# A change to a kernel

A Trainium2 kernel in Tile for eight cores. Each change is traced through the code before it is run; then its result is given, and at the end why.

## The inputs

From the reference program:

~~~python
kernel_name = 'mk_decoder_postln_d1_seqx_r8_bb1ab0'
~~~

The reference program's inputs, by name, type and shape, before any split over the cores:

~~~text
x: bfloat16 [128, 64, 128]
ctx_1024: bfloat16 [128, 64, 128]
L0_attn_norm_scale: bfloat16 [128]
L0_attn_in_w: bfloat16 [128, 512]
L0_attn_in_b: bfloat16 [512]
L0_attn_conv_w: bfloat16 [4, 256]
L0_attn_conv_b: bfloat16 [256]
L0_attn_xproj_w: bfloat16 [256, 96]
L0_attn_dt_w: bfloat16 [64, 256]
L0_attn_dt_b: bfloat16 [256]
L0_attn_A_log: bfloat16 [256, 16]
L0_attn_D: bfloat16 [256]
L0_attn_out_w: bfloat16 [256, 128]
L0_attn_out_b: bfloat16 [128]
L0_xattn_Wq: bfloat16 [128, 128]
L0_xattn_bq: bfloat16 [128]
L0_xattn_Wk: bfloat16 [128, 128]
L0_xattn_bk: bfloat16 [128]
L0_xattn_Wv: bfloat16 [128, 128]
L0_xattn_bv: bfloat16 [128]
L0_xattn_Wo: bfloat16 [128, 128]
L0_xattn_bo: bfloat16 [128]
L0_ffn_w_router: bfloat16 [8, 128]
L0_ffn_wg: bfloat16 [8, 128, 176]
L0_ffn_wu: bfloat16 [8, 128, 176]
L0_ffn_wd: bfloat16 [8, 176, 128]
L0_ffn_wg_s: bfloat16 [128, 176]
L0_ffn_wu_s: bfloat16 [128, 176]
L0_ffn_wd_s: bfloat16 [176, 128]
~~~

## The kernel

This version passes the check below.

~~~python
import ml_dtypes
import numpy as np
import concourse.bass as bass
from concourse import mybir
BF = mybir.dt.bfloat16
F16 = mybir.dt.float16
F32 = mybir.dt.float32
ACT = mybir.ActivationFunctionType
OP = mybir.AluOpType
AX = mybir.AxisListType
T = 64
P = "L0_attn_"
X = "L0_xattn_"
M = "L0_ffn_"
def input_shard_spec():
    ax = ("core_a", "core_b", "hbm")
    return {"x": (ax, None, None), "ctx_1024": (ax, None, None)}
def _consts():
    p = np.arange(128)
    parts = {}
    parts["ident"] = np.eye(128)
    parts["maskb"] = -(p[:, None] % 8 == np.arange(8)[None]).astype(np.float32)
    parts["id64"] = (p[:, None] % 64 == np.arange(64)[None]).astype(np.float32)
    parts["nblk"] = -(p[:, None] // 64 == p[None] // 64).astype(np.float32)
    parts["maskc"] = (p[:, None] // 16 == np.arange(8)[None]).astype(np.float32)
    s0 = np.zeros((128, 128))
    s0[0] = 1
    parts["sel0"] = s0
    ind = np.zeros((128, T, 8))
    for k in range(4):
        ind[k, max(0, 3 - k):] = 1
    ind[32] = 1
    parts["ind"] = ind.reshape(128, -1)
    se = np.zeros((128, 8, 128))
    for e in range(8):
        se[e, e] = 1
    parts["sele"] = se.reshape(128, -1)
    out = []
    for names in (("ident", "maskc", "sel0", "ind", "sele"), ("ident", "maskb", "id64", "nblk")):
        off, cols, o = {}, [], 0
        for k in names:
            off[k] = (o, parts[k].shape[1])
            o += parts[k].shape[1]
            cols.append(parts[k])
        out.append((np.concatenate(cols, 1), off))
    return out
def kernel(tc, ins, outs):
    nc = tc.nc
    out = outs[0]
    V, S, G, PE = nc.vector, nc.scalar, nc.gpsimd, nc.tensor
    x_d, ctx_d = ins["x"], ins["ctx_1024"]
    (arr, off), (arrb, offb) = _consts()
    table = nc.inline_tensor(arr.astype(np.float16))
    tableb = nc.inline_tensor(arrb.astype(ml_dtypes.bfloat16))
    TN = "h (p j) d -> p h j d"
    with tc.sbuf_pool(name="w", bufs=1) as wp, tc.sbuf_pool(name="a", bufs=1) as ap_, \
            tc.psum_pool(name="ps", bufs=1) as pp, \
            tc.tile_pool(name="dr", bufs=1, space=bass.MemoryType.DRAM) as dp, \
            nc.allow_non_contiguous_dma(reason="small per-partition vectors"):
        def W(shape, dt, name):
            return wp.tile(shape, dt, name=name, tag=name)
        def PS(shape=(128, 512), dt=F32, tag="ar"):
            return pp.tile(list(shape), dt, name="ps_" + tag, tag=tag, bufs=1 if tag[0] == "y" else 2)
        def BIG(shape, dt, name):
            return ap_.tile(shape, dt, name=name, tag=name[:3], bufs=3)
        def T2(shape, dt, name):
            return ap_.tile(shape, dt, name=name, tag="t2k", bufs=5)
        def SM(shape, name, bufs=2):
            return ap_.tile(shape, F32, name=name, tag=name, bufs=bufs)
        dma = nc.sync.dma_start
        dma2 = nc.scalar.dma_start
        cst = W([128, arr.shape[1]], F16, "cst")
        cstb = W([128, arrb.shape[1]], BF, "cstb")
        def C(name):
            o, n = off[name]
            return cst[:, o:o + n]
        def CB(name):
            o, n = offb[name]
            return cstb[:, o:o + n]
        def flat(t):
            return t.rearrange("p a c -> p (a c)")
        xt = W([128, 2, 4, 128], BF, "xt")
        dma(out=xt[:], in_=x_d[:, :, :].rearrange("(h b) t d -> h (b t) d", h=2).rearrange(TN, j=4))
        c1 = off["ident"][1] + off["maskc"][1]
        c2 = c1 + off["sel0"][1] + off["ind"][1]
        dma2(out=cst[:, 0:c1], in_=table[:, 0:c1])
        in_w = T2([128, 512], BF, "in_w")
        dma(out=in_w[:], in_=ins[P + "in_w"][:, :])
        nsc = W([128, 1], BF, "nsc")
        dma(out=nsc[:], in_=ins[P + "norm_scale"][:].rearrange("(p o) -> p o", o=1))
        cwb = T2([128, 4, 256], BF, "cwb")
        dma(out=cwb[:], in_=ins[P + "conv_w"][:, :].rearrange("k i -> (k i)").partition_broadcast(128).rearrange("p (k i) -> p k i", k=4))
        cw4 = W([4, 256], BF, "cw4")
        G.dma_start(out=cw4[:], in_=ins[P + "conv_w"][:, :])
        ib4 = W([4, 256], BF, "ib4")
        G.dma_start(out=ib4[:], in_=ins[P + "in_b"][0:256].partition_broadcast(4))
        bias_r = W([1, 512], BF, "bias_r")
        G.dma_start(out=bias_r[0:1, 0:256], in_=ins[P + "conv_b"][:].rearrange("(o i) -> o i", o=1))
        G.dma_start(out=bias_r[0:1, 256:512], in_=ins[P + "in_b"][256:512].rearrange("(o i) -> o i", o=1))
        dma(out=cst[:, c1:c2], in_=table[:, c1:c2])
        dma(out=cstb[:], in_=tableb[:, :])
        al = W([128, 256], BF, "al")
        dma(out=al[:], in_=ins[P + "A_log"][:, :].rearrange("(l g) n -> l (g n)", l=16).unsqueeze(1).to_broadcast([16, 8, 256]))
        xw = W([128, 2, 96], BF, "xw")
        dma(out=xw[:], in_=ins[P + "xproj_w"][:, :].rearrange("(p k) c -> p k c", k=2))
        dtw = W([97, 256], BF, "dtw")
        V.memset(dtw[64:96], 0.0)
        dma(out=dtw[0:64], in_=ins[P + "dt_w"][:, :])
        dma(out=dtw[96:97], in_=ins[P + "dt_b"][:].rearrange("(o i) -> o i", o=1))
        Dv = W([128, 2], BF, "Dv")
        dma(out=Dv[:], in_=ins[P + "D"][:].rearrange("(p k) -> p k", k=2))
        ow = W([128, 2, 128], BF, "ow")
        dma(out=ow[:], in_=ins[P + "out_w"][:, :].rearrange("(p k) c -> p k c", k=2))
        brow = W([128, 3, 4, 128], BF, "brow")
        G.memset(brow[:], 0.0)
        for k, nme in enumerate((P + "out_b", X + "bo", X + "bv")):
            dma(out=brow[0:1, k], in_=ins[nme][:].partition_broadcast(4).rearrange("(o a) c -> o a c", o=1))
        wr4 = W([128, 4, 128], BF, "wr4")
        for k, nme in enumerate(("Wq", "Wk", "Wv", "Wo")):
            dma(out=wr4[:, k], in_=ins[X + nme][:, :])
        bqk = W([128, 2], BF, "bqk")
        for k, nme in enumerate(("bq", "bk")):
            dma(out=bqk[:, k:k + 1], in_=ins[X + nme][:].rearrange("(p o) -> p o", o=1))
        ct = W([128, 2, 4, 128], BF, "ct")
        dma(out=ct[:], in_=ctx_d[:, :, :].rearrange("(h b) t d -> h (b t) d", h=2).rearrange(TN, j=4))
        dma(out=cst[:, c2:], in_=table[:, c2:])
        wrt = W([8, 128], BF, "wrt")
        dma(out=wrt[:], in_=ins[M + "w_router"][:, :])
        biasw = W([128, 512], F16, "biasw")
        Dz = [[W([128, 8, 16, 64], F16, f"Dz{h}{w}") for w in range(2)] for h in range(2)]
        Kz = [t[0] for t in Dz]
        def late(h, o, n):
            return Dz[h][1][:].rearrange("p a b c -> p (a b c)")[:, o:o + n].bitcast(BF)
        mo = [0]
        def moe_w(n):
            o = mo[0]
            mo[0] += n * 128
            return late(0, o, n * 128).rearrange("p (a c) -> p a c", c=128)
        mh = W([128, 8], F32, "mh")
        V.memset(mh[:], -0.5)
        def rstd(dst, var, eps):
            n = var.shape[-1]
            tmp = SM([128, n], "rs_t%d" % n)
            V.tensor_scalar(tmp[:], var, eps, None, OP.add)
            G.tensor_tensor(dst, tmp[:], mh[:, :n], OP.pow)
        st = [dict(), dict()]
        G.memzero(biasw[:].bitcast(mybir.dt.uint32))
        for w in range(2):
            for h in range(2):
                G.memzero(Dz[h][w][:].rearrange("p a b c -> p (a b c)").bitcast(mybir.dt.uint32))
        def rms(h):
            sq = T2([128, 4, 128], F32, "sq")
            for j in range(4):
                V.scalar_tensor_tensor(out=sq[:, j], in0=xt[:, h, j], scalar=1.0 / 128, in1=xt[:, h, j],
                                       op0=OP.mult, op1=OP.mult, accum_out=ss[:, h * 4 + j:h * 4 + j + 1])
        pwu = PS(tag="s1")
        for k in range(9):
            PE.matmul(pwu[:], xt[:, 0, 0], flat(xt[:, 0]), start=True, stop=True)
        ss = W([128, 8], F32, "ss")
        rms(0)
        rms(1)
        rs = W([128, 8], F32, "rs")
        V.tensor_scalar(ss[:], ss[:], 1e-6, None, OP.add)
        S.sqrt(rs[:], ss[:])
        V.reciprocal(rs[:], rs[:])
        nscf = W([128, 1], F32, "nscf")
        V.tensor_copy(nscf[:], nsc[:])
        w1 = T2([128, 512], F32, "w1")
        V.tensor_scalar(w1[:], in_w[:], nscf[:, 0:1], None, OP.mult)
        wc = W([128, 4, 256], F16, "wc")
        for k in range(4):
            V.tensor_tensor(wc[:, k], w1[:, 0:256], cwb[:, k], OP.mult)
        wgt = W([128, 256], F16, "wgt")
        V.tensor_copy(wgt[:], w1[:, 256:512])
        V.tensor_tensor(biasw[0:4, 0:256], cw4[:], ib4[:], OP.mult)
        V.tensor_copy(biasw[32:33, :], bias_r[:])
        def pre1(h):
            d = st[h]
            xn = ap_.tile([128, 4, 128], F16, name="xn", tag="tA", bufs=2)
            pt = PS((128, 512), F16, f"y{h}")
            for j in range(4):
                V.tensor_scalar(xn[:, j], xt[:, h, j], rs[:, h * 4 + j:h * 4 + j + 1], None, OP.mult)
                PE.transpose(pt[:, j * 128:(j + 1) * 128], xn[:, j], C("ident"))
            xnT = W([128, 24 + 512], F16, f"xnT{h}")
            V.memset(xnT[:, 0:24], 0.0)
            S.copy(xnT[:, 24:].rearrange("p (tq j b) -> p j b tq", j=4, b=8), pt[:].rearrange("p (j b tq) -> p j b tq", j=4, b=8))
            conv = W([128, 2, 512], F16, f"conv{h}")
            gate = W([128, 2, 512], F16, f"gate{h}")
            for k in range(2):
                pc = PS(tag="ar")
                for q in range(4):
                    PE.matmul(pc[:], wc[:, q, k::2], xnT[:, 8 * q:8 * q + 512], start=(q == 0), stop=False)
                PE.matmul(pc[:], biasw[:, k:256:2], C("ind"), start=False, stop=True)
                S.activation(conv[:, k], pc[:], ACT.Silu)
            d.update(conv=conv, gate=gate, xnT=xnT)
        def pre1g(h):
            d = st[h]
            for k in range(2):
                pg = PS(tag="ar")
                PE.matmul(pg[:], wgt[:, k::2], d["xnT"][:, 24:], start=True, stop=False)
                PE.matmul(pg[:], biasw[:, 256 + k::2], C("ind"), start=False, stop=True)
                S.activation(d["gate"][:, k], pg[:], ACT.Silu)
        def pre2(h):
            d = st[h]
            conv = d["conv"]
            px = PS((96, 512), tag=f"s{h}")
            for k in range(2):
                PE.matmul(px[:], xw[:, k], conv[:, k], start=(k == 0), stop=(k == 1))
            xp = W([97, 512], F16, f"xp{h}")
            V.memset(xp[96:97], 1.0)
            S.copy(xp[0:96], px[:])
            dT = T2([128, 2, 512], F16, "dT")
            scr = d["scr"] = dp.tile([128, 16, 2, 32], F16, name=f"scr{h}", tag=f"scr{h}")
            for k in range(2):
                pd = PS(tag=f"s{h}")
                PE.matmul(pd[:], dtw[:, k::2], xp[:].rearrange("p (w t b) -> p w b t", w=2, b=8), start=True, stop=True)
                S.activation(dT[:, k], pd[:], ACT.Softplus)
                dma(out=scr[:, :, k, :], in_=dT[:, k].rearrange("p (b t) -> p b t", t=32))
            d["dT"] = dT
        def load_dz(h, w):
            src = st[h]["scr"][:, w * 8:(w + 1) * 8].rearrange("(l a) b c t -> l b a (c t)", l=16)
            for l in range(16):
                (dma if w or l % 8 in (0, 1, 3, 5, 6) else G.dma_start)(out=Dz[h][w][l * 8:l * 8 + 8, :, l, :], in_=src[l])
        def pre3a(h):
            d = st[h]
            conv = d["conv"]
            pb = PS((128, 4, 32), tag=f"y{h}")
            for j in range(4):
                for k in range(2):
                    PE.matmul(pb[:, j], conv[:, k, j * 128:(j + 1) * 128], xw[:, k, 64:96], start=(j == 0 and k == 0),
                              stop=(j == 3 and k == 1), skip_group_check=True)
            bc = W([128, 4, 32], F16, f"bc{h}")
            V.tensor_copy(bc[:], pb[:])
            pc = PS(tag="ar")
            for k in range(2):
                PE.matmul(pc[:], xwc[:, k].rearrange("p b n -> p (b n)"), conv[:, k], start=(k == 0), stop=(k == 1))
            Cz = W([128, 64, 8], F16, f"Cz{h}")
            V.tensor_tensor(Cz[:], pc[:].rearrange("p (t b) -> p t b", b=8),
                            C("maskc").unsqueeze(1).to_broadcast([128, 64, 8]), OP.mult)
            d.update(Cz=Cz, bc=bc, Bz=[])
        def pre3(h):
            d = st[h]
            conv = d["conv"]
            uT = T2([128, 2, 512], F16, "uT")
            for k in range(2):
                V.tensor_tensor(uT[:, k].rearrange("p (w t b) -> p w t b", w=2, b=8), conv[:, k].rearrange("p (w t b) -> p w t b", w=2, b=8),
                                d["dT"][:, k].rearrange("p (w b t) -> p w t b", w=2, b=8), OP.mult)
            u = W([128, 4, 256], F16, f"u{h}")
            pu = PS((128, 1024), F16, f"y{h}")
            for j in range(4):
                for k in range(2):
                    PE.transpose(pu[:, j * 256 + k * 128: j * 256 + (k + 1) * 128], uT[:, k, j * 128:(j + 1) * 128], C("ident"))
            S.copy(u[:].rearrange("p j i -> p (j i)"), pu[:])
            d.update(u=u)
        def bz(h, j):
            d = st[h]
            t = ap_.tile([128, 128, 16], F16, name="Bz", tag="Bz", bufs=4)
            d["Bz"].append(t)
            for q in range(2):
                (V if j == 0 else G).tensor_tensor(
                    t[:, q * 64:(q + 1) * 64], C("ident")[:, q * 64:(q + 1) * 64].unsqueeze(2).to_broadcast([128, 64, 16]),
                    d["bc"][:, j, 0:16].unsqueeze(1).to_broadcast([128, 64, 16]), OP.mult)
        def mkucb(h):
            d = st[h]
            cbm = SM([128, 4, 16], "cbm")
            V.tensor_tensor(cbm[:], d["bc"][:, :, 0:16], d["bc"][:, :, 16:32], OP.mult)
            cb = SM([128, 4], "cb")
            V.tensor_reduce(cb[:], cbm[:], AX.X, OP.add)
            ucb = W([128, 4, 256], F16, f"ucb{h}")
            for j in range(4):
                V.tensor_scalar(ucb[:, j], d["u"][:, j], cb[:, j:j + 1], None, OP.mult)
            d["ucb"] = ucb
            d["ssm"] = W([128, 2, 512], F16, f"ssm{h}")
        CH = [(8 * c, 8) for c in range(8)]
        def dA_at(h, t):
            for c, (t0, n) in enumerate(CH):
                if t < t0 + n:
                    return st[h]["dA"][c][:, t - t0]
        def argexp(h, c):
            d = st[h]
            t0, n = CH[c]
            dA = BIG([128, 8, 256], F16, f"dA{h}_{c}")
            d.setdefault("dA", []).append(dA)
            for g2 in range(4):
                k, a0 = g2 // 2, g2 % 2 * 4
                tt = k * 32 + t0 % 32
                pa = PS(tag="ar")
                for q in range(4):
                    a = a0 + q
                    PE.matmul(pa[:, q * 128:(q + 1) * 128], Az[:, a * 2 + k].rearrange("p b n -> p (b n)"),
                              Dz[h][t0 // 32][:, a, :, tt:tt + n], start=(q == 0), stop=(q == 3), skip_group_check=True)
                S.activation(dA[:].rearrange("p t (k l a) -> p k a l t", k=2, l=16)[:, k, a0:a0 + 4],
                             pa[:].rearrange("p (a l t) -> p a l t", a=4, l=16), ACT.Exp)
                yield
        def rec_dbx(h, t):
            d = st[h]
            s = PS((128, 256), F32, f"s{h}")
            j, tl = t // 16, t % 16
            PE.matmul(s[:], d["Bz"][j][:, tl * 8:tl * 8 + 8, :].rearrange("p b n -> p (b n)"), d["u"][:, j], start=True, stop=(t == 0))
            d["s", t] = s
        def rec_step(h, t):
            d = st[h]
            if t < T - 1:
                if t == 0:
                    rec_dbx(h, 0)
                s = d.pop(("s", t))
                if t > 0:
                    PE.matmul(s[:], C("ident"), dA_at(h, t), start=False, stop=True)
                if t + 1 < T - 1:
                    rec_dbx(h, t + 1)
                sl = dA_at(h, t + 1)
                V.tensor_tensor(sl, s[:], sl, OP.mult)
            c, tl = t // 16, t % 16
            if tl == 0:
                py = d["py"] = PS((128, 2, 128), tag=f"y{h}")
                for k in range(2):
                    PE.matmul(py[:, k], dD[:, k], d["conv"][:, k, c * 128:(c + 1) * 128], start=(k == 0), stop=False, skip_group_check=True)
            py = d["py"]
            if tl == 8:
                for k in range(2):
                    PE.matmul(py[:, k], d["ucb"][:, c, k * 128:(k + 1) * 128], C("ident"), start=False, stop=False, skip_group_check=True)
            if t > 0:
                for k in range(2):
                    PE.matmul(py[:, k, tl * 8:tl * 8 + 8], dA_at(h, t)[:, k * 128:(k + 1) * 128], d["Cz"][:, t],
                              start=False, stop=(tl == 15 and k == 1), skip_group_check=True)
            if tl == 15:
                V.tensor_tensor(d["ssm"][:].rearrange("p k (b t) -> p k t b", b=8)[:, :, c * 16:(c + 1) * 16],
                                py[:].rearrange("p k (t b) -> p k t b", b=8),
                                d["gate"][:, :, c * 128:(c + 1) * 128].rearrange("p k (t b) -> p k t b", b=8), OP.mult)
        wT = W([128, 4, 128], BF, "wT")
        Vb = W([128, 8, 16, 2, 9], F16, "Vb")
        kT = T2([128, 16, 64], F16, "kT")
        def kv():
            pw = PS((128, 512), BF, "ar")
            for k in range(4):
                PE.transpose(pw[:, k * 128:(k + 1) * 128], wr4[:, k], CB("ident"))
            S.copy(wT[:].rearrange("p a c -> p (a c)"), pw[:])
            yield
            for h in range(2):
                pt = PS((128, 512), BF, "ar")
                for j in range(4):
                    PE.transpose(pt[:, j * 128:(j + 1) * 128], ct[:, h, j], CB("ident"))
                ctT = ap_.tile([128, 512], BF, name="ctT", tag="tA", bufs=2)
                S.copy(ctT[:].rearrange("p (q j) -> p j q", j=4), pt[:].rearrange("p (j q) -> p j q", j=4))
                yield
                pk = PS(tag="ar")
                PE.matmul(pk[:], wT[:, 1], ctT[:], start=True, stop=True)
                S.activation(kT[:, h * 8:(h + 1) * 8].rearrange("p b k -> p (b k)"), pk[:], ACT.Identity, bias=bqkf[:, 1:2])
                yield
                pv = PS((128, 4, 128), tag="ar")
                PE.matmul(pv[:].rearrange("p a c -> p (a c)"), C("sel0"), brow[:, 2].rearrange("p a c -> p (a c)"), start=True, stop=False, skip_group_check=True)
                for j in range(4):
                    PE.matmul(pv[:, j], ctT[:, j * 128:(j + 1) * 128], wT[:, 2], start=False, stop=(j == 3), skip_group_check=True)
                for b2 in range(2):
                    sl = slice(b2 * 64, (b2 + 1) * 64)
                    S.copy(Vb[sl, h * 4:(h + 1) * 4, :, b2, 0:8], pv[sl].rearrange("p j (a e) -> p j a e", e=8))
                yield
        def layernorm(ps, dst, split=True):
            stt = SM([128, 4, 6], "stt")
            mv = SM([128, 4, 2], "mv")
            for j in range(4):
                V.bn_stats(stt[:, j], ps[j])
                V.bn_aggr(mv[:, j], stt[:, j])
            rs = SM([128, 4], "lrs")
            rstd(rs[:], mv[:, :, 1], 1e-5)
            if split:
                nb = SM([128, 2], "lnb")
                V.scalar_tensor_tensor(out=nb[:], in0=mv[:, 0:2, 0], scalar=-1.0, in1=rs[:, 0:2], op0=OP.mult, op1=OP.mult)
            for j in range(4):
                if j < 2 and split:
                    S.activation(dst[:, j], ps[j], ACT.Identity, bias=nb[:, j:j + 1], scale=rs[:, j:j + 1])
                else:
                    V.tensor_scalar(dst[:, j], ps[j], mv[:, j, 0:1], rs[:, j:j + 1], OP.subtract, OP.mult)
        def two_banks(h, res, brow_k, mm):
            ps = []
            for b in range(2):
                t = PS((128, 2, 128), tag=f"y{h}" if b == 0 else f"s{h}")
                PE.matmul(flat(t[:]), C("ident"), flat(res[:, 2 * b:2 * b + 2]), start=True, stop=False, skip_group_check=True)
                PE.matmul(flat(t[:]), C("sel0"), flat(brow[:, brow_k, 0:2]), start=False, stop=False, skip_group_check=True)
                for j in range(2):
                    mm(t[:, j], 2 * b + j, j == 1)
                    ps.append(t[:, j])
            return ps
        def transpose4(src, name, tag):
            pt = PS((128, 512), F16, tag)
            for j in range(4):
                PE.transpose(pt[:, j * 128:(j + 1) * 128], src[:, j], C("ident"))
            o = ap_.tile([128, 512], F16, name=name, tag={"x1T": "tA"}.get(name, name), bufs=2)
            S.copy(o[:].rearrange("p (q j) -> p j q", j=4), pt[:].rearrange("p (j q) -> p j q", j=4))
            return o
        def attn(h):
            d = st[h]
            Y, SS = f"y{h}", f"s{h}"
            def mm1(o, j, last):
                for k in range(2):
                    PE.matmul(o, d["ssm"][:, k, j::4], ow[:, k], start=False, stop=(last and k == 1), skip_group_check=True)
            pr = two_banks(h, xt[:, h], 0, mm1)
            x1 = ap_.tile([128, 4, 128], F16, name="x1", tag="x1", bufs=2)
            layernorm(pr, x1)
            yield
            x1T = transpose4(x1, "x1T", Y)
            pq = PS(tag=Y)
            PE.matmul(pq[:], wT[:, 0], x1T[:], start=True, stop=True)
            qT = ap_.tile([128, 512], F16, name="qT", tag="qT", bufs=2)
            V.tensor_scalar(qT[:], pq[:], bqkf[:, 0:1], 1.0 / np.sqrt(8.0), OP.add, OP.mult)
            at = T2([64, 8, 16, 8], F16, "at")
            yield
            def scores(u):
                j, q = u // 2, u % 2
                ps_ = PS((128, 8, 64), tag=SS)
                for b2 in range(2):
                    b = j * 2 + b2
                    PE.matmul(flat(ps_[b2 * 64:(b2 + 1) * 64]), qT[:, b * 64:(b + 1) * 64],
                              flat(Kz[h][:, b, q * 8:(q + 1) * 8]), start=True, stop=True)
                mx = ap_.tile([128, 8], BF, name="mx", tag=f"mx{h}", bufs=2)
                V.tensor_reduce(mx[:], ps_[:], AX.X, OP.max)
                md = ap_.tile([128, 8, 64], BF, name="md", tag=f"md{h}", bufs=2)
                G.tensor_tensor(md[:], CB("id64").unsqueeze(1).to_broadcast([128, 8, 64]),
                                mx[:].unsqueeze(2).to_broadcast([128, 8, 64]), OP.mult)
                return md
            md = scores(0)
            yield
            po = None
            for u in range(8):
                j, q = u // 2, u % 2
                nxt = scores(u + 1) if u < 7 else None
                ps_ = PS((128, 8, 64), tag=SS)
                for a in range(8):
                    for b2 in range(2):
                        b = j * 2 + b2
                        PE.matmul(ps_[b2 * 64:(b2 + 1) * 64, a], Kz[h][:, b, q * 8 + a], qT[:, b * 64:(b + 1) * 64],
                                  start=(a == 0), stop=False, skip_group_check=True)
                PE.matmul(flat(ps_[:]), CB("nblk"), flat(md[:]), start=False, stop=True, skip_group_check=True)
                pT = ap_.tile([128, 8, 64], F16, name="pT", tag=f"pT{h}", bufs=2)
                S.activation(flat(pT[:]), flat(ps_[:]), ACT.Exp)
                yield
                if q == 0:
                    po = PS((64, 16, 2, 9), tag=Y)
                for a in range(8):
                    PE.matmul(po[:, q * 8 + a], pT[:, a], Vb[:, h * 4 + j, q * 8 + a], start=(q + a == 0),
                              stop=(q == 1 and a == 7), skip_group_check=True)
                d["pT"] = pT
                md = nxt
                if q == 1:
                    rc = ap_.tile([64, 16, 2], F32, name="rc", tag=f"rc{h}", bufs=2)
                    V.reciprocal(rc[:], po[:, :, :, 8])
                    for b2 in range(2):
                        V.tensor_tensor(at[:, j * 2 + b2], po[:, :, b2, 0:8], rc[:, :, b2].unsqueeze(2).to_broadcast([64, 16, 8]), OP.mult)
                yield
            pt = PS((128, 512), F16, Y)
            for b in range(8):
                PE.transpose(pt[:, b * 64:(b + 1) * 64], at[:, b].rearrange("p a e -> p (a e)"), C("ident")[0:64, 0:64])
            aT = ap_.tile([128, 512], F16, name="aT", tag="tA", bufs=2)
            (S.copy if h else V.tensor_copy)(aT[:], pt[:])
            def mm2(o, j, last):
                PE.matmul(o, aT[:, j::4], wT[:, 3], start=False, stop=last, skip_group_check=True)
            p2 = two_banks(h, x1, 1, mm2)
            x2 = ap_.tile([128, 4, 128], F16, name="x2", tag="x2", bufs=2)
            layernorm(p2, x2)
            d["x2"] = x2
            yield
        wrT = W([128, 8], BF, "wrT")
        wgA = moe_w(9)
        wuA = moe_w(9)
        wgB = moe_w(5)
        wuB = moe_w(10)
        wdA = moe_w(9)
        wdB = moe_w(5)
        cwz = [W([128, 512], F16, f"cwz{h}") for h in range(2)]
        def moe(h):
            d = st[h]
            x2 = d["x2"]
            x2T = transpose4(x2, "x2T", f"s{h}")
            def route():
                pl = PS((128, 4, 8), tag=f"s{h}")
                for j in range(4):
                    PE.matmul(pl[:, j], x2T[:, j * 128:(j + 1) * 128], wrT[:], start=(j == 0), stop=(j == 3), skip_group_check=True)
                lg = SM([128, 4, 8], "lg")
                V.tensor_copy(lg[:], pl[:])
                m8 = SM([128, 4, 8], "m8")
                for j in range(4):
                    V.max(m8[:, j], lg[:, j])
                ex = SM([128, 4, 8], "ex")
                V.tensor_tensor(ex[:], lg[:], m8[:, :, 0:1].to_broadcast([128, 4, 8]), OP.subtract)
                th = SM([128, 4, 8], "th")
                S.activation(flat(th[:]), flat(ex[:]), ACT.Tanh, scale=0.5)
                msk = SM([128, 4, 8], "msk")
                V.tensor_tensor(msk[:], lg[:], m8[:, :, 1:2].to_broadcast([128, 4, 8]), OP.is_ge)
                V.tensor_scalar(ex[:], th[:], -1.0, 1.0, OP.mult, OP.add)
                V.reciprocal(ex[:], ex[:])
                V.scalar_tensor_tensor(out=ex[:], in0=th[:], scalar=1.0, in1=ex[:], op0=OP.add, op1=OP.mult)
                z = SM([128, 4], "z")
                V.tensor_reduce(z[:], ex[:], AX.X, OP.add)
                V.tensor_tensor(ex[:], ex[:], msk[:], OP.mult)
                z2 = SM([128, 4], "z2")
                V.tensor_reduce(z2[:], ex[:], AX.X, OP.add)
                V.scalar_tensor_tensor(out=z2[:], in0=z[:], scalar=1e-20, in1=z2[:], op0=OP.mult, op1=OP.add)
                V.reciprocal(z2[:], z2[:])
                cw = ap_.tile([128, 4, 8], F16, name="cw", tag="cw", bufs=2)
                V.tensor_tensor(cw[:], ex[:], z2[:].unsqueeze(2).to_broadcast([128, 4, 8]), OP.mult)
                d["cw"] = cw
            def route2():
                pt = PS((8, 512), F16, f"s{h}")
                for j in range(4):
                    PE.transpose(pt[:, j * 128:(j + 1) * 128], d["cw"][:, j], C("ident"))
                V.tensor_copy(cwz[h][0:8, :], pt[:])
                scw = dp.tile([8, 512], F16, name=f"scw{h}", tag=f"scw{h}")
                dma(out=scw[:, :], in_=cwz[h][0:8, :])
                for e in range(2, 8, 2):
                    dma(out=xeb[e // 4][:, e % 4:e % 4 + 2], in_=scw[e:e + 2, :].rearrange("e t -> (e t)").partition_broadcast(128).rearrange("p (e t) -> p e t", e=2))
            xeb = [ap_.tile([128, 4, 512], F16, name="xe", tag="Bz", bufs=4) for _ in range(2)]
            xe = [xeb[e // 4][:, e % 4] for e in range(8)] + [x2T[:]]
            route()
            yield
            py = PS((128, 4, 128), tag=f"y{h}")
            for j in range(4):
                PE.matmul(py[:, j], x2T[:, j::4], C("ident"), start=(j == 0), stop=False, skip_group_check=True)
            blocks = [(wgA[:, 8], [(wuA[:, 8], 8)], wdA[:, 8]), (wgB[:, 4], [(wuB[:, 8], 8)], wdB[:, 4])]
            for e in range(8):
                blocks.append((wgA[:, e], [(wuA[:, e], e)], wdA[:, e]))
                if e % 2 == 1:
                    k = e // 2
                    blocks.append((wgB[:, k], [(wuB[:, e - 1], e - 1), (wuB[:, e], e)], wdB[:, k]))
            def mkxe(e):
                if e >= 2:
                    V.tensor_tensor(xe[e], x2T[:], xe[e], OP.mult)
                    return
                pb = PS(tag=f"s{h}")
                PE.matmul(pb[:], C("sele")[:, e * 128:(e + 1) * 128], cwz[h][:], start=True, stop=True)
                if e % 2 == 0:
                    V.tensor_tensor(xe[e], x2T[:], pb[:], OP.mult)
                else:
                    cb_ = ap_.tile([128, 512], F16, name="cbs", tag="cbs", bufs=2)
                    S.copy(cb_[:], pb[:])
                    V.tensor_tensor(xe[e], x2T[:], cb_[:], OP.mult)
            def down(i, hd):
                for j in range(4):
                    PE.matmul(py[:, j], hd[:, j::4], blocks[i][2], start=False,
                              stop=(i == len(blocks) - 1 and j == 3), skip_group_check=True)
            prev = None
            nx = 0
            for i, (wg, us, wd) in enumerate(blocks):
                pg = PS(tag=f"s{h}")
                PE.matmul(pg[:], wg, x2T[:], start=True, stop=True)
                sg = ap_.tile([128, 512], F16, name="sg", tag="sg", bufs=3)
                if i < 3:
                    S.activation(sg[:, 0:1], st[1]["pT"][:, 0, 0:1], ACT.Silu)
                S.activation(sg[:], pg[:], ACT.Silu)
                pu = PS(tag="ar")
                for q, (wu, e) in enumerate(us):
                    PE.matmul(pu[:], wu, xe[e], start=(q == 0), stop=(q == len(us) - 1))
                hd = ap_.tile([128, 512], F16, name="hd", tag="hd", bufs=4)
                V.tensor_tensor(hd[:], pu[:], sg[:], OP.mult)
                yield
                if prev is not None:
                    down(i - 1, prev)
                prev = hd
                if i == 1:
                    route2()
                for _ in range(2 if i == 1 else 1):
                    if i >= 1 and nx < 8:
                        mkxe(nx)
                        nx += 1
                yield
            down(len(blocks) - 1, prev)
            o = W([128, 4, 128], BF, f"o{h}")
            layernorm([py[:, j] for j in range(4)], o, split=False)
            n = 1 + h
            f = 512 // n
            ev = [late(1, h * 4096 + q * 4096 // n, 4096 // n).rearrange("p (r f) -> p r f", r=8) for q in range(n)]
            jj = 4 // n
            with tc.collective(replica_groups=[list(range(8))], shared_outs=ev, sems=n) as cc:
                for q in range(n):
                    cc.remote_dma_broadcast_einops(ev[q], flat(o[:, q * jj:(q + 1) * jj]), remote_sem=cc.sems[q], repeat="R p f -> S p R f")
                for q in range(n):
                    cc.wait_inc(cc.sems[q], 16, acquire=[ev[q]])
            dst = out[:, :, :].rearrange("(r h b) t c -> h r (b t) c", r=8, h=2)[h].rearrange("r (p j) c -> p r (j c)", j=4)
            for q in range(n):
                for r in range(0, 8, 2 * n):
                    (dma if r % (4 * n) else dma2)(out=dst[:, r:r + 2 * n, q * f:(q + 1) * f], in_=ev[q][:, r:r + 2 * n])
            yield
        def run(*gens):
            gens = list(gens)
            while gens:
                for g in list(gens):
                    if next(g, "end") == "end":
                        gens.remove(g)
        alc = W([128, 256], F32, "alc")
        V.tensor_scalar(alc[:], al[:], 85.0, None, OP.min)
        ae = W([128, 16, 16], F32, "ae")
        S.activation(ae[:].rearrange("p g n -> p (g n)"), alc[:], ACT.Exp)
        Az = W([128, 16, 8, 16], BF, "Az")
        for q in range(2):
            G.tensor_tensor(Az[:, q::2], ae[:, q::2].unsqueeze(2).to_broadcast([128, 8, 8, 16]),
                                          CB("maskb").unsqueeze(1).unsqueeze(3).to_broadcast([128, 8, 8, 16]), OP.mult)
        for h in range(2):
            pre1(h)
        xwc = W([128, 2, 8, 16], BF, "xwc")
        V.tensor_copy(xwc[:], xw[:, :, 80:96].unsqueeze(2).to_broadcast([128, 2, 8, 16]))
        for h in range(2):
            pre2(h)
        for w in range(2):
            for h in range(2):
                load_dz(h, w)
        for h in range(2):
            pre3a(h)
        bz(0, 0)
        pre3(0)
        bz(1, 0)
        pre3(1)
        dD = W([128, 2, 128], BF, "dD")
        Dvf = W([128, 2], F32, "Dvf")
        V.tensor_copy(Dvf[:], Dv[:])
        for k in range(2):
            V.tensor_scalar(dD[:, k], CB("ident"), Dvf[:, k:k + 1], None, OP.mult)
        for h in range(2):
            mkucb(h)
        for t in cwz:
            G.memzero(t[:].bitcast(mybir.dt.uint32))
        G.memset(Vb[:], 0.0)
        for b2 in range(2):
            G.memset(Vb[b2 * 64:(b2 + 1) * 64, :, :, b2, 8:9], 1.0)
        bqkf = W([128, 2], F32, "bqkf")
        G.tensor_copy(bqkf[:], bqk[:])
        def moe_weights():
            for t in (wgB, wuB, wdB):
                G.memzero(flat(t[:]).bitcast(mybir.dt.uint32))
            for (dst, dstB, nme) in ((wgA, wgB, "wg"), (wuA, wuB, "wu")):
                src = ins[M + nme][:, :, :].rearrange("e h i -> h e i")
                ss = ins[M + nme + "_s"][:, :]
                dma(out=dst[:, 0:8], in_=src[:, :, 0:128])
                dma(out=dst[:, 8], in_=ss[:, 0:128])
                for par in range(2):
                    if nme == "wg":
                        dma(out=dstB[:, 0:4, par * 64:par * 64 + 48], in_=src[:, par::2, 128:176])
                    else:
                        dma(out=dstB[:, par:8:2, par * 64:par * 64 + 48], in_=src[:, par::2, 128:176])
                dma(out=dstB[:, (4 if nme == "wg" else 8), 0:48], in_=ss[:, 128:176])
            sd = ins[M + "wd"][:, :, :].rearrange("e i h -> i e h")
            sds = ins[M + "wd_s"][:, :]
            dma(out=wdA[:, 0:8], in_=sd[0:128])
            dma(out=wdA[:, 8], in_=sds[0:128])
            for par in range(2):
                dma(out=wdB[par * 64:par * 64 + 48, 0:4], in_=sd[128:176, par::2])
            dma(out=wdB[0:48, 4], in_=sds[128:176])
        def load_kz(h):
            for a in range(16):
                (dma if a % 2 else G.dma_start)(out=Kz[h][a * 8:a * 8 + 8, :, a, :], in_=kT[a * 8:a * 8 + 8, h * 8:(h + 1) * 8])
        def bg(h):
            for c in range(1, len(CH)):
                if c == 2:
                    S.copy(st[h]["gate"][:, :, 0:1], st[h]["dA"][1][:, 0, 0:2].unsqueeze(2))
                    pre1g(h)
                yield from argexp(h, c)
                if c == 5:
                    if h == 0:
                        yield from kv()
                        pt = PS((128, 8), BF, "ar")
                        PE.transpose(pt[:], wrt[:], CB("ident")[0:8, 0:8])
                        S.copy(wrT[:], pt[:])
                        load_kz(0)
                        load_kz(1)
        run(argexp(0, 0))
        run(argexp(1, 0))
        LAG = 8
        work = [bg(0), bg(1)]
        for p in range(T + LAG):
            for h in range(2):
                t = p - h * LAG
                if 0 <= t < T:
                    if t % 16 == 0 and t + 16 < T:
                        bz(h, t // 16 + 1)
                    rec_step(h, t)
                    next(work[h], None)
        for w in work:
            for _ in w:
                pass
        moe_weights()
        def chain(h):
            yield from attn(h)
            yield from moe(h)
        g0, g1 = chain(0), chain(1)
        n0 = 0
        def go(g, n=1):
            for _ in range(n):
                next(g, None)
        go(g0, 4)
        n0 = 4
        for n1 in range(19):
            go(g1)
            if n0 < 21:
                go(g0)
                n0 += 1
        go(g0, 21 - n0)
        go(g0, 3)
        go(g1)
        go(g0, 3)
        go(g1)
        go(g0, 2)
        run(g0, g1)
~~~

## The check

Each version is built for the chip and then run in the instruction-level simulator with its race detector on. The run must end, and the outputs must be finite and agree with the reference within bounds. A version can fail by a data race, a semaphore race, a deadlock, NaN or inf, wrong values, a read of memory that it has not written, or a refusal by the build. The simulator fills memory that was never written with NaN and refuses most reads of bytes that still belong to an earlier tile. Tile gives a tile its slot at its first write; tiles of one tag take their slots in the order in which the code first writes them, while other ready work may be reordered; a deadlock over slots is found when the kernel is built. The race detector takes semaphore waits and drains, with what follows from them, as order. Queue order serves between TensorE's matmuls and transposes, except in the row-tile case below; on another engine it does not order a compute instruction's write after an earlier compute instruction's read, whatever the distance. It also counts as data races, when nothing orders them, two engines on one PSUM bank and 32-partition quadrant, reads included; two matmuls from different row tiles of one tiling mode into one bank and quadrant; and two Pool instructions in which different Q7 cores both read or both write the same 16 partitions, the cores being counted from each operand's start partition. A wait on an engine's compute instruction covers its earlier compute instructions. Most reads of SBUF or PSUM bytes last written under another tensor's name are refused, padding included.

## Change 1, to the kernel above

~~~diff
--- before.py
+++ after.py
@@ -287,8 +287,10 @@
                 pa = PS(tag="ar")
                 for q in range(4):
                     a = a0 + q
-                    PE.matmul(pa[:, q * 128:(q + 1) * 128], Az[:, a * 2 + k].rearrange("p b n -> p (b n)"),
-                              Dz[h][t0 // 32][:, a, :, tt:tt + n], start=(q == 0), stop=(q == 3), skip_group_check=True)
+                    for r in range(2):
+                        rr = slice(r * 64, r * 64 + 64)
+                        PE.matmul(pa[:, q * 128 + r * 64:q * 128 + r * 64 + 64], Az[rr, a * 2 + k].rearrange("p b n -> p (b n)"),
+                                  Dz[h][t0 // 32][rr, a, r * 8:r * 8 + 8, tt:tt + n], start=(q + r == 0), stop=(q + r == 4), skip_group_check=True)
                 S.activation(dA[:].rearrange("p t (k l a) -> p k a l t", k=2, l=16)[:, k, a0:a0 + 4],
                              pa[:].rearrange("p (a l t) -> p a l t", a=4, l=16), ACT.Exp)
                 yield
@@ -296,18 +298,21 @@
             d = st[h]
             s = PS((128, 256), F32, f"s{h}")
             j, tl = t // 16, t % 16
-            PE.matmul(s[:], d["Bz"][j][:, tl * 8:tl * 8 + 8, :].rearrange("p b n -> p (b n)"), d["u"][:, j], start=True, stop=(t == 0))
+            rr = slice(tl // 4 * 32, tl // 4 * 32 + 32)
+            PE.matmul(s[:], d["Bz"][j][rr, tl * 8:tl * 8 + 8, :].rearrange("p b n -> p (b n)"), d["u"][rr, j], start=True, stop=(t == 0))
             d["s", t] = s
         def rec_step(h, t):
             d = st[h]
             if t < T - 1:
-                if t == 0:
+                if t == 0 and ("s", 0) not in d:
                     rec_dbx(h, 0)
                 s = d.pop(("s", t))
                 if t > 0:
                     PE.matmul(s[:], C("ident"), dA_at(h, t), start=False, stop=True)
-                if t + 1 < T - 1:
-                    rec_dbx(h, t + 1)
+                if h == 0 or t + LAG >= T - 1:
+                    for h2, t2 in ((0, t + 1), (1, t + 1 - LAG)) if h == 0 else ((1, t + 1),):
+                        if 0 <= t2 < T - 1:
+                            rec_dbx(h2, t2)
                 sl = dA_at(h, t + 1)
                 V.tensor_tensor(sl, s[:], sl, OP.mult)
             c, tl = t // 16, t % 16
~~~

### Trace

Step 1, the hunks.
- Hunk 1 (`argexp`): each K=128 matmul into `pa` (tag "ar", one 2 KiB bank, 2 slots) becomes two K=64 matmuls. `r=0` takes rows 0-63 and `r=1` rows 64-127 of `Az` and `Dz`, and each writes 64 columns. The start and stop expressions use `q + r`.
- Hunk 2a (`rec_dbx`): the K=128 matmul into `s` (tag `s0` or `s1`, 2 slots each) becomes K=32 on rows `tl // 4 * 32` onward of `Bz` and `u`.
- Hunk 2b (`rec_step`): the guard for `t == 0` also tests the dictionary, and the h=0 step now issues `rec_dbx` for both halves. The h=1 step issues its own only when `t + LAG >= T - 1`.

Step 2, values of hunk 1. Does dropping half the contraction lose terms? `load_dz` writes `Dz[h][w][l * 8:l * 8 + 8, :, l, :]`, and `G.memzero` clears the rest. On partitions 0-63 only l = 0..7 is non-zero, and on 64-127 only l = 8..15. The new moving operand `[rr, a, r*8:r*8+8, tt:tt+n]` takes exactly those l values, so the dropped products are zeros. `Az[rr, ...]` keeps 128 stationary columns (b n), so the output still spans 128 partitions. Moving size is 8 x 8 = 64 columns, and the output range `q*128 + r*64` to +64 matches. Over q and r the ranges are 0-63, 64-127, ..., 448-511, all 512 once. The activation reads `(a l t)` with a stride of 128, l a stride of 8, so the layout is unchanged. The values agree.

Step 3, flags of hunk 1. `start=(q + r == 0)` is true only for q=0, r=0. `stop=(q + r == 4)` is true only for q=3, r=1. (q=3, r=0 gives 3.) One start clears the bank's bits on the four quadrants, and the later matmuls name fresh columns, so they overwrite. Executed in order, this is correct.

Step 4, may the matmuls be taken as in order? For h=0, c=0, g2=0, the TensorE queue holds:
- q=0, r=0: operands start at partition 0 with 64 rows, output `pa[:, 0:64]`, partitions 0-127.
- q=0, r=1: operands start at partition 64 with 64 rows, output `pa[:, 64:128]`, partitions 0-127.
- q=1, r=0: back to row tile 0, output `pa[:, 128:192]`, and so on to eight matmuls.

The row tile follows from where the operands start in SBUF, so these are row tiles 0 and 64 of one 64-row tiling mode. Both outputs lie in one bank, since `pa` is a single 2 KiB tile, and in all four quadrants. The columns are disjoint, yet the PSUM page of the Trainium skill states that different row tiles may not access one PSUM bank at the same time, and that two TensorE writes from different row tiles into one bank and quadrant raise the collision, at 4 or more fp32 columns per matmul. Here there are 64 columns.

Step 5, does anything order them? Between the r=0 and r=1 matmuls the code has no other engine's instruction. `S.activation(dA...)` reads `pa` only after all eight, and no data dependency passes from one matmul of the pair to the other. Tile leaves these two TensorE instructions with queue order only, and the check says queue order serves except across row tiles. The pair is therefore unordered, and it counts as a race by the check's own list. It occurs in every `argexp` group: 4 groups x 8 chunks x 2 halves. The first is met in `run(argexp(0, 0))`, before the recurrence. The finding is a data race in a PSUM bank.

Step 6, hunk 2a values. `bz` forms `Bz` as the identity times `bc`, so `Bz[p, tl*8+b, n]` is non-zero only at p = tl*8+b. For tl=0 rows 0-7 lie in rr 0-31; for tl=7 rows 56-63 lie in 32-63; for tl=15 rows 120-127 lie in 96-127. All non-zero rows are kept, and `u` takes the same rows. The starts 0, 32, 64 and 96 are legal row positions.

Step 7, hunk 2a row tiles. Could two 32-row matmuls meet in one bank? Each `s` tile gets one `rec_dbx` matmul, then the 128-row `C("ident")` matmul, which is another tiling mode. When the slot comes back two steps later, the new write follows the `V.tensor_tensor(sl, s[:], sl, OP.mult)` read, which waited on the earlier matmuls, so those are ordered by semaphores. `s0` and `s1` tiles are live in separate banks. This place shows no same-mode pair.

Step 8, hunk 2b trips.
- p=0, h=0, t=0: `("s", 0)` is absent, so `rec_dbx(0, 0)` runs, then `rec_dbx(0, 1)`; t2 for half 1 is -7 and is skipped.
- p=7, t=7: `(0, 8)` and `(1, 0)`.
- p=8, h=0: `(0, 9)` and `(1, 1)`; then h=1, t=0 finds `("s", 0)` in its dictionary and pops it. Two `s1` slots are held, both available.
- p=9, h=0 asks for `(1, 2)`, whose slot is freed by half 1's vector step at p=8, already issued.
- p=23 asks for `(1, 16)`; `bz(1, 1)` was issued at p=8.
- p=62, h=0: half 0's t2 is 63 and is skipped, and `(1, 55)` is issued.
- p=63: h=0 does not enter the branch; h=1, t=55 has 55 + 8 = 63, so it issues `(1, 56)`, and so on to `(1, 62)` at t=61.

Every pop finds its key, none is issued twice, and no slot cycle appears.

Step 9, weighing. Values, flags, slots and operand starts hold. What stands against the version is step 4: alternating row tiles 0 and 64 write one bank and all its quadrants with nothing between but queue order. It does not depend on the schedule. The forecast is a data race, reported on `pa` among the first `argexp` matmuls.

Verdict before the run: it fails with a data race (chance of passing: 4 in 100).

### Result

The version failed with a data race.

~~~text
concourse.bass_interp.WorkerRaceCondition: Worker process crashed during simulation: 1 (exit code 1), 2 (exit code 1), 3 (exit code 1), 4 (exit code 1), 5 (exit code 1), 6 (exit code 1), 7 (exit code 1), 8 (exit code 1)
Worker 1 raised bass_rust.PsumBankConflict: PSUM bank conflict (core 0): PE WRITE(ps_ar_475) and the earlier PE WRITE(ps_ar_475) both use PSUM bank 3, partitions 0-31, and nothing orders them: the earlier instruction is PE instruction #180 and engine PE is only synchronized with PE instructions through #170. PSUM collision: two Tensor Engine matmuls from different row tiles (stationary operands at SBUF partitions 0 and 64, tiling mode 64x128) write the same PSUM bank quadrant (partitions 0-127 and 0-127) without ordering. The PE array runs different row tiles of one tiling mode concurrently; o [cut]
Prior Instruction I-476 :  PE Matmult wait:S[DMASW4_88]>=16 out=[dt.float32@ps_ar_475_set:[[512, 128], [1, 64]]] in=[dt.float16@Dz00_158_set:[[8192, 64], [64, 8], [1, 8]], dt.bfloat16@Az_217_set:[[2048, 64], [1, 128]]] start_tensor_calc=True stop_tensor_calc=False tile_size=(64, 128) tile_position=(0, 0) ldweights=False  layer=timed_kernel
Current Instruction I-477 :  PE Matmult wait:S[DMASW0_88]>=32 out=[dt.float32@ps_ar_475_set+64:[[512, 128], [1, 64]]] in=[dt.float16@Dz00_158_set+524800:[[8192, 64], [64, 8], [1, 8]], dt.bfloat16@Az_217_set+131072:[[2048, 64], [1, 128]]] start_tensor_calc=False stop_tensor_calc=False tile_size=(64, 128) tile_position=(64, 0) ldweights=False  layer=timed_kernel
Prior Instruction Traceback:
File "kernel.py", line 668, in kernel
run(argexp(0, 0))
File "kernel.py", line 591, in run
if next(g, "end") == "end":
File "kernel.py", line 292, in argexp
PE.matmul(pa[:, q * 128 + r * 64:q * 128 + r * 64 + 64], Az[rr, a * 2
~~~

## Trying a fix

Steps 4 and 5 found this fault. PE instruction #180 (I-476) has tile_position (0, 0); I-477 has (64, 0). Both write `ps_ar_475` in bank 3, and PE is synchronized only through #170. A repair must give each row tile its own bank; reordering `r` inside one `pa` still leaves a crossing.

~~~diff
--- before.py
+++ after.py
@@ -285,13 +285,14 @@
                 k, a0 = g2 // 2, g2 % 2 * 4
                 tt = k * 32 + t0 % 32
-                pa = PS(tag="ar")
+                pas = [PS((128, 256), tag="ar") for _ in range(2)]
                 for q in range(4):
                     a = a0 + q
                     for r in range(2):
                         rr = slice(r * 64, r * 64 + 64)
-                        PE.matmul(pa[:, q * 128 + r * 64:q * 128 + r * 64 + 64], Az[rr, a * 2 + k].rearrange("p b n -> p (b n)"),
-                                  Dz[h][t0 // 32][rr, a, r * 8:r * 8 + 8, tt:tt + n], start=(q + r == 0), stop=(q + r == 4), skip_group_check=True)
-                S.activation(dA[:].rearrange("p t (k l a) -> p k a l t", k=2, l=16)[:, k, a0:a0 + 4],
-                             pa[:].rearrange("p (a l t) -> p a l t", a=4, l=16), ACT.Exp)
+                        PE.matmul(pas[r][:, q * 64:q * 64 + 64], Az[rr, a * 2 + k].rearrange("p b n -> p (b n)"),
+                                  Dz[h][t0 // 32][rr, a, r * 8:r * 8 + 8, tt:tt + n], start=(q == 0), stop=(q == 3), skip_group_check=True)
+                for r in range(2):
+                    S.activation(dA[:].rearrange("p t (k l a) -> p k a l t", k=2, l=16)[:, k, a0:a0 + 4, r * 8:r * 8 + 8],
+                                 pas[r][:].rearrange("p (a l t) -> p a l t", a=4, l=8), ACT.Exp)
                 yield
         def rec_dbx(h, t):
~~~

Each "ar" tile now receives four matmuls from one row tile, 256 columns in all, and its own activation reads exactly those columns. A slot passes to another row tile only after that read. PSUM stays at eight banks: two each for ar, s0 and s1, one each for y0 and y1. Each group now uses both ar slots, a small deadlock risk, since earlier holders finish without it. A fault in the `rec_dbx` hunks that the first race hid is the larger risk. Chance of passing: 86 in 100.

The patched version passed the check.

The run confirms that separate "ar" tiles for the two row tiles remove the race, with the other hunks kept; it tested none of those alone, and the patched version was not run on a chip. This cures the fault. The words "must give each row tile its own bank" above are too strict: the message faults two writes "without ordering", so a semaphore wait between the two row tiles' matmuls in one bank would also be a repair, as would the 128-row matmul of the version before. The patch gives up the single activation per group, and the spare "ar" slot that let the next group's matmuls overlap this group's activation. The printed code shows no other place to mend.

## Why change 1 failed

The rule stands in the Trainium skill's PSUM page and in the check: two matmuls from different row tiles of one tiling mode must not write one bank and quadrant unordered. Before the change every `argexp` matmul took all 128 rows, one row tile, so queue order sufficed. A chip would be harmed: the page gives error 1004 for such writes at 4 or more fp32 columns per matmul, and here there are 64.

The trace in hindsight. The forecast was right, by the reported cause; steps 4 and 5 decided it, and the pair is the first in `run(argexp(0, 0))`, as forecast.

Step 7 is false in one detail, "Each `s` tile gets one `rec_dbx` matmul, then the 128-row `C("ident")` matmul": the tile of t=0 gets only the `rec_dbx` matmul, since `if t > 0:` guards the other. Its conclusion is untouched, because each `s` tile still has only one 32-row matmul.

Step 7 rested on the vector read ordering reuse of an `s` slot. The patched version keeps hunks 2a and 2b and passes, which agrees with steps 6, 7 and 8 on the 32-row operands, the issue order and the slots.

To carry over. When a matmul's contraction is split into partition slices to skip zeros, check whether the pieces start at different row tiles of one tiling mode yet write one PSUM bank and quadrant; disjoint columns and TensorE queue order do not separate them.
